# A change to a kernel

A Trainium2 kernel in raw Bass. Each change is traced through the code before it is run; then its result is given, and at the end why.

## The inputs

The reference program's inputs, by name, type and shape:

~~~text
x: float32 [8, 56, 128]
ctx_1024: float32 [8, 1500, 128]
L0_xattn_sa_ln_g: float32 [128]
L0_xattn_sa_ln_b: float32 [128]
L0_xattn_sa_in_w: float32 [384, 128]
L0_xattn_sa_in_b: float32 [384]
L0_xattn_sa_out_w: float32 [128, 128]
L0_xattn_sa_out_b: float32 [128]
L0_xattn_ca_q_ln_g: float32 [128]
L0_xattn_ca_q_ln_b: float32 [128]
L0_xattn_ca_kv_ln_g: float32 [128]
L0_xattn_ca_kv_ln_b: float32 [128]
L0_xattn_ca_in_w: float32 [384, 128]
L0_xattn_ca_in_b: float32 [384]
L0_xattn_ca_out_w: float32 [128, 128]
L0_xattn_ca_out_b: float32 [128]
L0_xattn_moe_ln_g: float32 [128]
L0_xattn_moe_ln_b: float32 [128]
L0_xattn_router_w: float32 [8, 128]
L0_xattn_router_b: float32 [8]
L0_xattn_e_fc1_w: float32 [8, 512, 128]
L0_xattn_e_fc1_b: float32 [8, 512]
L0_xattn_e_fc2_w: float32 [8, 128, 512]
L0_xattn_e_fc2_b: float32 [8, 128]
L1_xattn_Wq: float32 [128, 128]
L1_xattn_bq: float32 [128]
L1_xattn_Wk: float32 [128, 128]
L1_xattn_bk: float32 [128]
L1_xattn_Wv: float32 [128, 128]
L1_xattn_bv: float32 [128]
L1_xattn_Wo: float32 [128, 128]
L1_xattn_bo: float32 [128]
L1_xattn_ln_gamma: float32 [128]
L1_xattn_ln_beta: float32 [128]
~~~

## The kernel

This version passes the check below. Parts that the changes do not touch are left out, as marked.

~~~python
from contextlib import ExitStack
import numpy as np
import concourse.bass as bass
from concourse import mybir
ALU = mybir.AluOpType
ACT = mybir.ActivationFunctionType
AX = mybir.AxisListType
F32 = mybir.dt.float32
BF16 = mybir.dt.bfloat16
B, L, D, T = 8, 56, 128, 1500
H, DH = 16, 8
E, DFF = 8, 512
EPS = 1e-5
N = B * L
TT, TP = 4, 112
# ... lines 16 to 35 left out
CPE = DFF // D
WB = 3
N_LN = 5
RB0, TRI0 = 3 * D, 3 * D + E
K_STEP, BACK_STEP, V_STEP, MX_STEP, FORTH_STEP, CTX_STEP = 0, 3, 4, 6, 7, STEPS - 3
def tiles_of_step():
    per = (3, 3, 3, 2, 2, 2, 2, 1, 1, 1, 2, 2)
    at = [sum(per[:k]) for k in range(STEPS + 1)]
    assert at[-1] == TILES and at[MX_STEP] >= TILES // 2
    return [range(at[k], at[k + 1]) for k in range(STEPS)]
# ... lines 46 to 52 stand in the diff
        self.par = c % 2
        self.u = c if it is None else it * 2 + c
    def __add__(self, d):
        return Unit(self.s, self.it, self.c + d)
    def exists(self):
        return self.it is not None or 0 <= self.c < B
    def count(self, per, off):
        base = (B * self.s + self.c) * per + off
        return base if self.it is None else self.it * (2 * per) + base
    def pass_par_count(self, per, off):
        base = self.c // 2 * per + off
        return base if self.it is None else self.it * per + base
    def par_count(self, per, off):
        base = (B // 2 * self.s + self.c // 2) * per + off
        return base if self.it is None else self.it * per + base
def wait(eng, sem, value):
    if not isinstance(value, int) or value > 0:
        eng.wait_ge(sem, value)
def run_windows(eng, s, window):
    window(Unit(s, None, 0))
    with eng.Fori(0, 2) as it:
        window(Unit(s, it, 1))
        window(Unit(s, it, 2))
    for u in range(5, B):
        window(Unit(s, None, u))
def build_kernel(nc, x_in, ctx_in, ctxT_in, watt_in, vec_in, rows_in, rwT_in, w1T_in, w2T_in, b2_in,
                 ident_in, mask_in, out):
    with ExitStack() as ctx:
        def sb(name, shape, dt=F32):
            return ctx.enter_context(nc.sbuf_tensor(name, shape, dt))
        def sem(name):
            return ctx.enter_context(nc.semaphore(name))
        ST = ctx.enter_context(nc.psum_tensor("ST", [128, 2, 2, 512], F32))
        SM = ctx.enter_context(nc.psum_tensor("SM", [128, 2, 512], F32))
        PO = ctx.enter_context(nc.psum_tensor("PO", [128, 512], F32))
        MI = ctx.enter_context(nc.psum_tensor("MI", [128, 512], F32))
        MX = [ST[0:MROWS * 4, k % 2, 0, 4 * PC:4 * PC + L].bitcast(BF16) for k in (MX_STEP, 1)]
        OT = ST[:, FORTH_STEP % 2, 1, 4 * PC:4 * PC + L]
        ident = sb("ident", [128, 128])
        identb = sb("identb", [128, 128], BF16)
        vec = sb("vec", [128, 3 * WB + 2 * N_LN + E * CPE])
        rows = sb("rows", [TP, 3 * D + E + E * E])
        watt = sb("watt", [128, 3, 4, 128])
        rwT = sb("rwT", [128, E])
        b2 = sb("b2", [E, 128])
        xt = sb("xt", [TP, TT, D])
        xn = sb("xn", [TP, TT, D])
        hT = sb("hT", [128, N])
        xstat = sb("xstat", [TP, TT, 6])
        xmv = sb("xmv", [TP, TT, 2])
        xvar = sb("xvar", [TP, TT])
# ... lines 104 to 109 stand in the diff
        qall = sb("qall", [SROWS, PAIRS, N], BF16)
        qst = [sb(f"qst{i}", [KROWS, PAIRS, PC], BF16) for i in range(2)]
        kf = sb("kf", [128, T])
        kr = sb("kr", [128, T])
        ksplit = [sb(f"ksplit{i}", [128, 3, T], BF16) for i in range(2)]
        kst = [sb(f"kst{i}", [KROWS, PAIRS, TPAD], BF16) for i in range(2)]
        cx = [sb(f"cx{i}", [KC, NCH, D]) for i in range(2)]
# ... lines 117 to 126 left out
        attnT = sb("attnT", [128, N])
# ... lines 128 to 132 left out
        q_sa, k_sa = qf, qr
# ... lines 134 to 142 left out
        lg = sb("lg", [TP, TT, E])
        cmp = qbd[0:TP].rearrange("p s h q -> p (s h q)")[:, 0:2 * TT * E * E].rearrange(
            "p (s t e f) -> p s t e f", s=2, t=TT, e=E)
        rank = sb("rank", [TP, TT, E])
        top = sb("top", [TP, 3, TT])
        gates = sb("gates", [TP, TT, E])
        gT = sb("gT", [E, N])
        moe = sb("moe", [128, 4 * DFF + CPE * N])
        w1s = [moe[:, DFF * i:DFF * (i + 1)] for i in range(2)]
        w2s = [moe[:, DFF * (2 + i):DFF * (3 + i)].rearrange("f (c d) -> f c d", d=D) for i in range(2)]
        h1 = moe[:, 4 * DFF:].rearrange("f (c n) -> f c n", c=CPE)
        def tile_bank(j, banks):
            if j % banks < banks - 2:
                return ST[0:PC, 1, j % banks, 0:THIRD]
            return SM[0:PC, j % 2, 0:THIRD]
        def bias_q(layer):
            return vec[:, WB * layer:WB * layer + 1]
# ... lines 160 to 163 left out
        def ln_vec(n, which):
            at = 3 * WB + 2 * n + which
            return vec[:, at:at + 1]
        LN_SA, LN_CAQ, LN_CAKV, LN_MOE, LN_L1 = range(N_LN)
        X_LN = (LN_SA, LN_CAQ, LN_MOE, LN_L1)
        B1_AT = 3 * WB + 2 * N_LN
        ld_mask = sem("ld_mask")
        ld_x, ld_vec, ld_w, ld_ones = sem("ld_x"), sem("ld_vec"), sem("ld_w"), sem("ld_ones")
        ld_ctx = [sem(f"ld_ctx{i}") for i in range(2)]
        ld_xT = [sem(f"ld_xT{i}") for i in range(2)]
        ld_exp = [sem(f"ld_exp{i}") for i in range(2)]
        padded, v_ones = sem("padded"), sem("v_ones")
        identb_ready = sem("identb_ready")
        xstat_ready, xmv_ready, xvar_ready, xrstd_ready, xn_ready = (
            sem("xstat_ready"), sem("xmv_ready"), sem("xvar_ready"), sem("xrstd_ready"), sem("xn_ready"))
        lnt_full, hT_ready, qp_full, qf_ready, qp_read, qr_ready, q2_ready, qsplit_ready = (
# ... lines 180 to 186 stand in the diff
        sa_exp, sa_tp_full, sa_pt, sa_pv, sa_po, sa_pot, sa_rden, sa_norm, sa_ont, sa_att = (
            sem("sa_exp"), sem("sa_tp_full"), sem("sa_pt"), sem("sa_pv"), sem("sa_po"), sem("sa_pot"),
            sem("sa_rden"), sem("sa_norm"), sem("sa_ont"), sem("sa_att"))
        wabs_ready, gam_full, gam_ready, thr_ready, tern1, tern2, tern3, wq_ready = (
            sem("wabs_ready"), sem("gam_full"), sem("gam_ready"), sem("thr_ready"), sem("tern1"), sem("tern2"),
            sem("tern3"), sem("wq_ready"))
        cstat_ready, cmv_ready, cvar_ready, crstd_ready, cn_ready = (
            sem("cstat_ready"), sem("cmv_ready"), sem("cvar_ready"), sem("crstd_ready"), sem("cn_ready"))
        xt_full, xt_evac, kp_full, k_evac, kr_done, k2_done, k3_done, vp_full, v_evac = (
            sem("xt_full"), sem("xt_evac"), sem("kp_full"), sem("k_evac"), sem("kr_done"), sem("k2_done"),
            sem("k3_done"), sem("vp_full"), sem("v_evac"))
        kst_loaded = [[sem(f"kst_loaded{h}{p}") for p in range(2)] for h in range(2)]
        qst_ready, sm_full, sm_red, nmx_ready, m1_ready, mparts_ready, mx_full, mx_evac = (
            sem("qst_ready"), sem("sm_full"), sem("sm_red"), sem("nmx_ready"), sem("m1_ready"),
            sem("mparts_ready"), sem("mx_full"), sem("mx_evac"))
        shift_loaded = [[sem(f"shift_loaded{h}{p}") for p in range(2)] for h in range(2)]
        st_full, exp_done, pv_done, po_evac, pot_full, rden_ready, norm_done, ont_full, ont_evac = (
            sem("st_full"), sem("exp_done"), sem("pv_done"), sem("po_evac"), sem("pot_full"),
            sem("rden_ready"), sem("norm_done"), sem("ont_full"), sem("ont_evac"))
        rt_full, lg_ready, cmp_ready, rank_ready, top_ready, gexp_in, gexp_done, gate_step, gates_ready = (
            sem("rt_full"), sem("lg_ready"), sem("cmp_ready"), sem("rank_ready"), sem("top_ready"),
            sem("gexp_in"), sem("gexp_done"), sem("gate_step"), sem("gates_ready"))
        gt_full, gT_ready, b2_full, b2_added = sem("gt_full"), sem("gT_ready"), sem("b2_full"), sem("b2_added")
        fc1_full, gelu_done, fc2_step, expert_added = (
            sem("fc1_full"), sem("gelu_done"), sem("fc2_step"), sem("expert_added"))
        stored = sem("stored")
        block = ctx.enter_context(nc.Block())
        @block.sync
        def _(sp):
            sp.dma_start(xt[:], x_in.rearrange("(t p) d -> p t d", p=TP)).then_inc(ld_x, 16)
            sp.dma_start(ident[:], ident_in).then_inc(ld_x, 16)
            sp.dma_start(vec[:], vec_in).then_inc(ld_vec, 16)
            sp.dma_start(watt[:], watt_in.rearrange("l w i o -> i l w o")).then_inc(ld_w, 16)
# ... lines 220 to 228 left out
            load_ctx(Unit(0, None, 0))
            load_ctx(Unit(0, None, 1))
            sp.dma_start(mask[:], mask_in).then_inc(ld_mask, 16)
            sp.dma_start(rows[:], rows_in.partition_broadcast(TP)).then_inc(ld_vec, 16)
            sp.dma_start(rwT[:], rwT_in).then_inc(ld_vec, 16)
# ... lines 234 to 237 left out
            def load_qall(n):
                sp.wait_ge(qsplit_ready, n + 1)
                for t in range(TERMS):
                    sp.dma_start(qall[t * PR:(t + 1) * PR], qsplit[:, Q_PART[t], :]).then_inc(qall_loaded, 16)
            sp.wait_ge(padded, 1)
            for stack in kst:
                width = stack.shape[2]
                sp.dma_start(stack[SROWS:KROWS], ones_rows[:, 0:width].unsqueeze(1).broadcast_to(
# ... lines 246 to 259 left out
            def window(n):
                if n.s == 0 and (n + 3).exists():
                    load_ctx(n + 3)
                if (n + 1).exists():
                    restack(n + 1, 1)
                shift(n, 1)
                if (n + 2).exists():
                    restack(n + 2, 0)
                if (n + 1).exists():
                    shift(n + 1, 0)
                if n.s == 1 and (n + 3).exists():
                    load_xT(n + 3)
            u0, u1 = Unit(0, None, 0), Unit(0, None, 1)
            load_ctx(Unit(0, None, 2))
            restack(u0, 0)
            restack(u0, 1)
# ... lines 276 to 279 left out
            shift(u0, 0)
            run_windows(sp, 0, window)
            v0 = Unit(1, None, 0)
            load_xT(v0)
            load_xT(v0 + 1)
            restack(v0, 0)
            restack(v0, 1)
# ... lines 287 to 295 left out
            load_xT(v0 + 2)
            restack(v0 + 1, 0)
            shift(v0, 0)
            run_windows(sp, 1, window)
            sp.wait_ge(x_added, 3)
            sp.dma_start(out.rearrange("(t p) d -> p t d", p=TP), xt[:]).then_inc(stored, 16)
            sp.wait_ge(stored, 16)
        @block.gpsimd
        def _(pool):
# ... lines 305 to 310 stand in the diff
            def spread_q(b):
                pool.wait_ge(sa_q, 1)
                wait(pool, sa_sm_full, b - 1)
                nc.gpsimd.tensor_tensor(
                    qbd[:, b % 2], q_sa[:, L * b:L * (b + 1)].unsqueeze(1).broadcast_to([128, H, L]),
                    mask[:, 0:H].unsqueeze(2).broadcast_to([128, H, L]), ALU.mult).then_inc(sa_qbd, 1)
            def token_rstd(n):
                pool.wait_ge(xvar_ready, n + 1)
                nc.gpsimd.tensor_tensor(xrstd[:], xvar[:], half_neg[0:TP, 0:TT], ALU.pow).then_inc(xrstd_ready, 1)
# ... lines 320 to 322 left out
            def k_rest(n, i):
                wait(pool, k3_done, n.count(3, i - 2))
                pool.wait_ge(k_evac, n.count(6, 2 * i + 2))
# ... lines 326 to 341 left out
            def window(n):
                ln_unit = n + 3 if n.s == 0 and (n + 3).exists() else None
                if (n + 2).exists():
# ... lines 345 to 347 left out
            u0, u1 = Unit(0, None, 0), Unit(0, None, 1)
# ... lines 349 to 351 left out
            for i in range(SA_STEPS):
                if i + 2 < B:
                    spread_q(i + 2)
                if i == 0:
                    ctx_rstd(u0)
                if i == 3:
                    ctx_rstd(u1)
                if i == 8:
                    ctx_rstd(u0 + 2)
                for kind, unit, third in SA_PIECES.get(i - 1, ()):
                    if kind == "k":
                        k_rest(u0, third)
                for kind, unit, third in SA_PIECES.get(i - 3, ()):
                    if kind == "k":
                        k_third_part(u0, third)
# ... lines 367 to 370 left out
            v0 = Unit(1, None, 0)
# ... lines 372 to 376 left out
        def _(act):
# ... lines 378 to 385 left out
            def evac_xT(n, thirds=range(3)):
                for i in thirds:
                    act.wait_ge(xt_full, n.count(3, i + 1))
                    if i == 0 and (n.it is not None or n.c >= 2):
                        act.wait_ge(vp_full, (n + -2).count(3, 3))
                    nc.scalar.activation(xT[n.par][:, THIRD * i:THIRD * (i + 1)], MI[:, 0:THIRD], ACT.Identity,
                                         bias=ln_vec(LN_CAKV, 1), scale=ln_vec(LN_CAKV, 0)).then_inc(xt_evac, 1)
            def evac_k(n, i):
# ... lines 394 to 399 left out
                nc.scalar.activation(kf[:, c], MI[:, 0:THIRD], ACT.Identity, bias=bias_k(n.s + 1)).then_inc(k_evac, 1)
                nc.scalar.activation(ksplit[n.par][:, 0, c], MI[:, 0:THIRD], ACT.Identity,
                                     bias=bias_k(n.s + 1)).then_inc(k_evac, 1)
            def evac_v(n, i):
                act.wait_ge(vp_full, n.count(3, i + 1))
                if i == 0:
                    if n.s == 0 and n.it is None and n.c < 2:
                        act.wait_ge(v_ones, 1)
                    else:
                        act.wait_ge(pv_done, (n + -2).count(STEPS, STEPS))
                dst = vaug[n.par][:, CPT * i:CPT * (i + 1), 0:H * VW].rearrange(
                    "k b (h c) -> k b h c", c=VW)[:, :, :, 0:DH]
                nc.scalar.activation(dst, MI[0:KC, :].rearrange("k (b h c) -> k b h c", b=CPT, c=DH),
                                     ACT.Copy).then_inc(v_evac, 1)
            def evac_mx(n, half):
                act.wait_ge(mx_full, n.count(2, half + 1))
                prev = n + -1
                if n.s or n.it is not None or n.c >= 1:
                    act.wait_ge(shift_loaded[half][prev.par], prev.par_count(16, 16))
                nc.scalar.activation(mrow[:, half, :], MX[half], ACT.Copy
                                     ).then_inc(mx_evac, 1)
# ... lines 421 to 425 left out
            def evac_po(n):
                act.wait_ge(pv_done, n.count(STEPS, STEPS))
                nc.scalar.activation(po[:], PO[:, 0:2 * PC], ACT.Copy).then_inc(po_evac, 1)
            def evac_on(n):
                act.wait_ge(ld_vec, 64)
                act.wait_ge(ont_full, n.count(1, 1))
                nc.scalar.activation(attnT[:, bass.ds(n.u * L, L)], OT, ACT.Identity,
                                     bias=bias_v(n.s + 1)).then_inc(ont_evac, 1)
            def window(n):
                for k in range(STEPS):
                    if k == 1:
                        evac_mx(n, 1)
                    if k == MX_STEP and (n + 1).exists():
                        evac_mx(n + 1, 0)
                    if k == FORTH_STEP and (n + -1).exists():
                        evac_on(n + -1)
                    exp_step(n, k)
                    if k == 0 and (n + -1).exists():
                        evac_po(n + -1)
                    if 0 <= k - K_STEP < 3 and (n + 2).exists():
                        evac_k(n + 2, k - K_STEP)
                    if 0 <= k - V_STEP < 3 and (n + 1).exists():
# ... lines 448 to 453 stand in the diff
                evac_on(last)
            act.wait_ge(ld_vec, 64)
            act.wait_ge(sa_kp_full, 1)
            nc.scalar.activation(k_sa[:], PO[:, 0:N], ACT.Identity, bias=bias_k(0)).then_inc(sa_k, 1)
            evac_sa_v()
            u0, u1 = Unit(0, None, 0), Unit(0, None, 1)
            def evac_piece(kind, unit, third):
# ... lines 461 to 470 stand in the diff
                    evac_piece(*pieces[0])
                if 0 <= i - 4 < B:
                    b = i - 4
                    act.wait_ge(sa_ont, b + 1)
                    nc.scalar.activation(attnT[:, L * b:L * (b + 1)], ST[:, (i - 1) % 2, 1, 4 * PC:4 * PC + L],
# ... lines 476 to 484 left out
                if 0 <= i - 2 < B:
                    b = i - 2
                    act.wait_ge(sa_pv, b + 1)
                    wait(act, sa_pot, b)
                    nc.scalar.activation(po[:], PO[:, 0:2 * PC], ACT.Copy).then_inc(sa_po, 1)
                if len(pieces) > 1:
                    evac_piece(*pieces[1])
# ... lines 492 to 498 stand in the diff
            for i in range(3):
                evac_k(v0, i)
            act.wait_ge(gexp_in, 1)
            nc.scalar.activation(gates[:], lg[:], ACT.Exp).then_inc(gexp_done, 1)
            def gelus(it):
                for i in range(2 * CPE):
                    act.wait_ge(ld_vec, 64)
                    act.wait_ge(fc1_full, it * (2 * CPE) + (i + 1))
                    if not isinstance(it, int) or i >= CPE:
                        act.wait_ge(fc2_step, it * (2 * CPE) + (i + 1 - CPE))
                    c = i % CPE
                    nc.scalar.activation(h1[:, c], ST[:, c // 2, c % 2, 0:N], ACT.Gelu,
                                         bias=vec[:, bass.ds(it * (2 * CPE) + (B1_AT + i), 1)]).then_inc(gelu_done, 1)
            gelus(0)
# ... lines 513 to 522 stand in the diff
        def _(dve):
            def token_ln(n):
                if n == 0:
                    dve.wait_ge(ld_x, 32)
                elif n == 3:
                    dve.wait_ge(expert_added, E)
                else:
                    dve.wait_ge(x_added, n)
                for t in range(TT):
                    last = nc.vector.bn_stats(xstat[:, t], xt[:, t])
                last.then_inc(xstat_ready, 1)
                dve.wait_ge(xstat_ready, n + 1)
                for t in range(TT):
# ... lines 536 to 538 left out
                nc.vector.tensor_scalar(xvar[:], xmv[:, :, 1], EPS, None, ALU.add).then_inc(xvar_ready, 1)
                dve.wait_ge(xrstd_ready, n + 1)
                for t in range(TT):
                    last = nc.vector.tensor_scalar(xn[:, t], xt[:, t], xmv[:, t, 0:1], xrstd[:, t:t + 1],
                                                   ALU.subtract, ALU.mult)
                last.then_inc(xn_ready, 1)
            def token_gain(n):
# ... lines 546 to 559 stand in the diff
                dve.wait_ge(qr_ready, n + 1)
                nc.vector.tensor_copy(qsplit[:, 1], qr[:]).then_inc(q2_ready, 1)
                dve.wait_ge(q2_ready, n + 1)
                nc.vector.tensor_tensor(qsplit[:, 2], qr[:], qsplit[:, 1], ALU.subtract).then_inc(qsplit_ready, 1)
# ... lines 564 to 570 left out
            def ctx_aggregate(n):
# ... lines 572 to 575 left out
                nc.vector.tensor_scalar(cvar[:], cmv[:, :, 1], EPS, None, ALU.add).then_inc(cvar_ready, 1)
# ... lines 577 to 612 left out
            def normalise(bank, full, rden_sem, done, full_at, rden_at, par):
# ... lines 614 to 617 left out
                nc.vector.tensor_tensor(on[:, par], heads[:, :, 0:DH],
                                        rden[:].unsqueeze(2).broadcast_to([L, H, DH]), ALU.mult).then_inc(done, 1)
            def normalise_unit(n):
                normalise(MI, pot_full, rden_ready, norm_done, n.count(1, 1), n.count(1, 1), n.par)
# ... lines 622 to 631 stand in the diff
                if not nxt.exists():
                    max_parts(n, 1)
                for k in range(STEPS):
                    if nxt.exists():
                        first, rest = STEP_TILES[k][0], STEP_TILES[k][1:]
                        if k == 5 and ln_unit is not None:
                            dve.wait_ge(cstat_ready, ln_unit.count(1, 1))
                        reduce_tile(nxt, first)
                        if k == 0:
                            max_parts(n, 1)
                    if k == BACK_STEP and (n + -1).exists():
                        normalise_unit(n + -1)
                    if nxt.exists():
                        if k == STEPS - 1 and k_unit.exists():
                            place_q(k_unit)
                        for j in rest:
                            reduce_tile(nxt, j)
                        if TILES // 2 - 1 in STEP_TILES[k]:
                            max_parts(nxt, 0)
                    if 0 <= k - K_STEP - 1 < 3 and k_unit.exists():
                        k_second_part(k_unit, k - K_STEP - 1)
# ... lines 653 to 660 left out
            u0, u1 = Unit(0, None, 0), Unit(0, None, 1)
# ... lines 662 to 665 left out
            ctx_stats(u0, every)
            token_gain(0)
            nc.vector.tensor_copy(identb[:], ident[:]).then_inc(identb_ready, 1)
            dve.wait_ge(ld_mask, 16)
            dve.wait_ge(sa_qp_full, 1)
            nc.vector.tensor_scalar(q_sa[:], MI[:, 0:N], bias_q(0), None, ALU.add).then_inc(sa_q, 1)
            dve.wait_ge(cstat_ready, u0.count(1, 1))
            ctx_aggregate(u0)
            nc.vector.tensor_reduce(wabs[:], watt[:, 2], AX.X, ALU.add, apply_absolute_value=True
                                    ).then_inc(wabs_ready, 1)
            for i in range(SA_STEPS):
                if i < B:
                    dve.wait_ge(sa_sm_full, i + 1)
                    wait(dve, sa_sub, i)
                    scores = SM[0:PC, 0, 0:N].rearrange("q (p k) -> q p k", p=PAIRS)
# ... lines 681 to 683 left out
                    nc.vector.tensor_tensor(p_sa[:, i % 2], scores,
                                            nmx_sa[:].unsqueeze(2).broadcast_to([PC, PAIRS, L]), ALU.add
                                            ).then_inc(sa_sub, 1)
                if 0 <= i - 3 < B:
                    normalise(SM[:, 1], sa_pot, sa_rden, sa_norm, i - 2, i - 2, (i - 3) % 2)
                for kind, unit, third in SA_PIECES.get(i - 2, ()):
                    if kind == "k":
                        k_second_part(u0, third)
                if i == 0:
                    dve.wait_ge(gam_full, 1)
                    nc.vector.tensor_copy(gam[:], MI[:, 0:4]).then_inc(gam_ready, 1)
                    ctx_normalise(u0, (0, 1))
                if i == 1:
                    ctx_normalise(u0, (2,))
# ... lines 698 to 705 left out
                if i == 6:
                    ctx_stats(u0 + 2, every)
                if i == 7:
                    dve.wait_ge(cstat_ready, (u0 + 2).count(1, 1))
                    ctx_aggregate(u0 + 2)
                if i in (9, 10, 11):
                    ctx_normalise(u0 + 2, (i - 9,))
# ... lines 713 to 717 left out
            nc.vector.tensor_scalar(thr[:, 0], gam[:], EPS, 0.5, ALU.add, ALU.mult)
            nc.vector.tensor_scalar(thr[:, 1], gam[:], EPS, -0.5, ALU.add, ALU.mult).then_inc(thr_ready, 1)
            dve.wait_ge(thr_ready, 1)
            for w in range(4):
                nc.vector.tensor_scalar(wt[:, 0, w], watt[:, 2, w], thr[:, 0, w:w + 1], None, ALU.is_gt)
                last = nc.vector.tensor_scalar(wt[:, 1, w], watt[:, 2, w], thr[:, 1, w:w + 1], None, ALU.is_lt)
# ... lines 724 to 727 left out
            for w in range(4):
                last = nc.vector.scalar_tensor_tensor(out=wt[:, 1, w], in0=wt[:, 0, w], scalar=gam[:, w:w + 1],
                                                      in1=watt[:, 2, w], op0=ALU.mult, op1=ALU.subtract)
            last.then_inc(tern3, 1)
            dve.wait_ge(tern3, 1)
            nc.vector.tensor_tensor(watt[:, 2], watt[:, 2], wt[:, 1], ALU.add).then_inc(wq_ready, 1)
            def start_pass(s):
                first = Unit(s, None, 0)
                place_q(first)
                place_q(first + 1)
                for j in range(TILES):
                    reduce_tile(first, j, banks=4)
                    if j in (1, 4, 7):
                        k_second_part(first + 1, j // 3)
                    if j == TILES // 2 + 1:
                        max_parts(first, 0)
            def finish_pass(s):
                normalise_unit(Unit(s, None, B - 1))
                add_projection(s + 1)
            start_pass(0)
            run_windows(dve, 0, window)
            finish_pass(0)
            v0 = Unit(1, None, 0)
            token_ln(2)
# ... lines 752 to 758 stand in the diff
            other = lg[:].unsqueeze(2).broadcast_to([TP, TT, E, E])
            tri = rows[:, TRI0:TRI0 + E * E].unsqueeze(1).broadcast_to([TP, TT, E * E])
            nc.vector.tensor_tensor(cmp[:, 0], other, mine, ALU.is_gt)
            nc.vector.tensor_tensor(cmp[:, 1], other, mine, ALU.is_equal)
            nc.vector.tensor_reduce(top[:, 0], lg[:], AX.X, ALU.max).then_inc(cmp_ready, 1)
# ... lines 764 to 768 left out
            nc.vector.tensor_tensor(both, both, eq, ALU.add).then_inc(cmp_ready, 1)
            dve.wait_ge(cmp_ready, 3)
            nc.vector.tensor_reduce(rank[:], cmp[:, 0], AX.X, ALU.add)
            nc.vector.tensor_tensor(lg[:], lg[:], top[:, 0].unsqueeze(2).broadcast_to([TP, TT, E]), ALU.subtract
# ... lines 773 to 779 left out
            nc.vector.tensor_reduce(top[:, 1], gates[:], AX.X, ALU.add).then_inc(gate_step, 1)
# ... lines 781 to 783 left out
            nc.vector.tensor_tensor(gates[:], gates[:], top[:, 2].unsqueeze(2).broadcast_to([TP, TT, E]), ALU.mult
                                    ).then_inc(gates_ready, 1)
            for i in range(3):
                k_second_part(v0, i)
            def add_experts(it):
                for j in range(2):
                    dve.wait_ge(fc2_step, it * (2 * CPE) + (j + 1) * CPE)
                    wait(dve, expert_added, it * 2 + j)
                    for t in range(TT):
                        last = nc.vector.scalar_tensor_tensor(
                            out=xt[:, t], in0=SM[0:TP, j, D * t:D * (t + 1)], scalar=gates[:, t, bass.ds(it * 2 + j, 1)],
                            in1=xt[:, t], op0=ALU.mult, op1=ALU.add)
# ... lines 796 to 798 left out
            nc.vector.tensor_copy(gT[:], MI[0:E, 0:N]).then_inc(gT_ready, 1)
            dve.wait_ge(b2_full, 1)
            dve.wait_ge(expert_added, 2)
            nc.vector.tensor_tensor(xt[:], xt[:], MI[0:TP, :].rearrange("p (t d) -> p t d", t=TT), ALU.add
                                    ).then_inc(b2_added, 1)
            dve.wait_ge(b2_added, 1)
            with dve.Fori(1, E // 2) as it:
# ... lines 806 to 811 left out
            finish_pass(1)
        @block.tensor
        def _(pe):
            mm = nc.tensor.matmul
# ... lines 816 to 837 stand in the diff
                pe.wait_ge(cn_ready, n.count(3, i + 1))
                for c in range(CPT):
                    last = nc.tensor.transpose(MI[:, KC * c:KC * (c + 1)], cx[n.par][:, CPT * i + c],
                                               ident[0:KC, 0:KC])
                last.then_inc(xt_full, 1)
                return xt_evac, n.count(3, i + 1)
            def project_k(n, i, prev):
                misc_free(prev)
                if n.s == 0:
                    pe.wait_ge(xt_evac, n.count(3, i + 1))
                else:
                    pe.wait_ge(ld_xT[n.par], n.pass_par_count(16, 16))
                mm(MI[:, 0:THIRD], watt[:, n.s + 1, 1], xT[n.par][:, THIRD * i:THIRD * (i + 1)],
                   start=True, stop=True).then_inc(kp_full, 1)
                return k_evac, n.count(6, 2 * i + 2)
            def project_v(n, i, prev):
                misc_free(prev)
                if i == 0 and n.s == 0:
                    pe.wait_ge(xt_evac, n.count(3, 3))
                for c in range(CPT):
                    at = KC * (CPT * i + c)
                    last = mm(MI[0:KC, D * c:D * (c + 1)], xT[n.par][:, at:at + KC], watt[:, n.s + 1, 2],
                              start=True, stop=True)
                last.then_inc(vp_full, 1)
                return v_evac, n.count(3, i + 1)
# ... lines 863 to 866 left out
            def transpose_po(bank):
                for half in range(2):
                    for hh in range(2):
                        at = 256 * half + (128 - VW) * hh
                        last = mm(bank[0:L, at:at + 128], po[:, PC * half + L * hh:PC * half + L * (hh + 1)],
                                  ident[:], start=True, stop=True, skip_group_check=True)
                return last
            def output_back(n, prev):
                misc_free(prev)
                pe.wait_ge(po_evac, n.count(1, 1))
                transpose_po(MI).then_inc(pot_full, 1)
                return norm_done, n.count(1, 1)
            def output_forth(n):
                pe.wait_ge(norm_done, n.count(1, 1))
                mm(OT, on[:, n.par].rearrange("q h d -> q (h d)"), ident[0:L, 0:L], start=True, stop=True
                   ).then_inc(ont_full, 1)
            def scores(n, k):
# ... lines 884 to 887 left out
                for cc in range(2):
                    at = KC * (2 * (k % HSTEP) + cc)
                    for p in range(4):
                        last = mm(ST[:, k % 2, cc, PC * p:PC * (p + 1)], kst[n.par][:, 4 * half + p, at:at + 128],
# ... lines 892 to 895 left out
                if k == MX_STEP and (n + 1).exists():
                    transpose_max(n + 1, 0)
                if k == FORTH_STEP and (n + -1).exists():
                    output_forth(n + -1)
            def max_tile(n, j, banks=2):
# ... lines 901 to 907 left out
                mm(tile_bank(j, banks), qst[n.par][0:SROWS, j // 3], kst[n.par][0:SROWS, j // 3, at:at + THIRD],
                   start=True, stop=True).then_inc(sm_full, 1)
            def values(n, k):
# ... lines 911 to 914 left out
                if k < HSTEP:
                    pe.wait_ge(v_evac, n.count(3, (2 * k + 1) // CPT + 1))
                for cc in range(2):
                    c = 2 * (k % HSTEP) + cc
                    for p in range(4):
                        at = 2 * VW * (4 * half + p)
                        last = mm(PO[32 * p:32 * p + 32, PC * half:PC * (half + 1)], vaug[n.par][:, c, at:at + 32],
                                  PT[0:KC, k % 2, cc, PC * p:PC * (p + 1)], start=(k == 0 and cc == 0),
                                  stop=(k % HSTEP == HSTEP - 1 and cc == 1), skip_group_check=True)
                last.then_inc(pv_done, 1)
            def window(n):
# ... lines 926 to 932 stand in the diff
                    prev = (v_evac, n.count(3, 3))
                for k in range(STEPS):
                    scores(n, k)
                    tiles = list(STEP_TILES[k]) if nxt.exists() else []
                    if tiles:
                        max_tile(nxt, tiles[0])
                    if k:
                        values(n, k - 1)
                    elif prv.exists():
                        values(prv, STEPS - 1)
                    for j in tiles[1:-1]:
                        max_tile(nxt, j)
                    if 0 <= k - K_STEP < 3 and k_unit.exists():
                        prev = project_k(k_unit, k - K_STEP, prev)
                    if k == BACK_STEP and prv.exists():
                        prev = output_back(prv, prev)
                    if 0 <= k - V_STEP < 3 and nxt.exists():
                        prev = project_v(nxt, k - V_STEP, prev)
                    if 0 <= k - CTX_STEP < 3 and ln_unit is not None:
                        prev = transpose_ctx(ln_unit, k - CTX_STEP, prev)
                    if len(tiles) > 1:
                        max_tile(nxt, tiles[-1])
# ... lines 955 to 961 stand in the diff
            mm(PO[:, 0:N], watt[:, 0, 1], hT[:], start=True, stop=True).then_inc(sa_kp_full, 1)
            for i in range(2):
                for c in range(4):
                    b = 4 * i + c
                    last = mm(ST[0:L, 0, i, D * c:D * (c + 1)], hT[:, L * b:L * (b + 1)], watt[:, 0, 2],
# ... lines 967 to 971 left out
            mm(MI[:, 0:4], mean_w[:], wabs[:], start=True, stop=True).then_inc(gam_full, 1)
            prev = (gam_ready, 1)
            def piece(kind, unit, third, prev):
# ... lines 975 to 983 stand in the diff
                    pe.wait_ge(sa_qbd, i + 1)
                    if i == 0:
                        pe.wait_ge(sa_k, 1)
                    wait(pe, sa_sub, i)
                    for p in range(PAIRS):
                        last = mm(SM[0:PC, 0, L * p:L * (p + 1)],
# ... lines 990 to 994 left out
                if 0 <= i - 1 < B:
# ... lines 996 to 1000 left out
                    for p in range(PAIRS):
                        last = nc.tensor.transpose(ST[0:L, b % 2, p // 4, PC * (p % 4):PC * (p % 4 + 1)],
                                                   p_sa[:, b % 2, p], ident[0:PC, 0:PC])
                    last.then_inc(sa_tp_full, 1)
                if 0 <= i - 4 < B:
# ... lines 1006 to 1010 left out
                    nc.tensor.transpose(ST[:, (i - 1) % 2, 1, 4 * PC:4 * PC + L],
                                        on[:, b % 2].rearrange("q h d -> q (h d)"), ident[0:L, 0:L]
                                        ).then_inc(sa_ont, 1)
                if 0 <= i - 2 < B:
# ... lines 1015 to 1019 left out
                    for p in range(PAIRS):
                        half, q = p // 4, p % 4
                        last = mm(PO[32 * q:32 * q + 32, PC * half:PC * (half + 1)],
# ... lines 1023 to 1027 left out
                    prev = piece(*pieces[1], prev)
                if 0 <= i - 3 < B:
                    b = i - 3
                    pe.wait_ge(sa_po, b + 1)
                    wait(pe, sa_norm, b)
                    transpose_po(SM[:, 1]).then_inc(sa_pot, 1)
# ... lines 1034 to 1049 stand in the diff
                last = Unit(s, None, B - 1)
                values(last, STEPS - 1)
# ... lines 1052 to 1058 stand in the diff
            v0 = Unit(1, None, 0)
# ... lines 1060 to 1071 stand in the diff
                    if c == 0:
                        pe.wait_ge(ld_exp[j], it * 32 + 32)
                    if not isinstance(it, int) or i >= CPE:
                        pe.wait_ge(gelu_done, it * (2 * CPE) + (i + 1 - CPE))
                    mm(ST[:, c // 2, c % 2, 0:N], w1s[j][:, D * c:D * (c + 1)], hT[:], start=True, stop=True
                       ).then_inc(fc1_full, 1)
# ... lines 1078 to 1083 stand in the diff
                        last = mm(SM[0:TP, j, D * t:D * (t + 1)], h1[:, c, TP * t:TP * (t + 1)], w2s[j][:, c],
                                  start=(c == 0 and t == 0), stop=(c == CPE - 1), skip_group_check=True)
                    last.then_inc(fc2_step, 1)
                fc1(0)
# ... lines 1088 to 1092 left out
            misc_free(prev)
            pe.wait_ge(gates_ready, 1)
            for t in range(TT):
                last = nc.tensor.transpose(MI[0:E, TP * t:TP * (t + 1)], gates[:, t], ident[0:TP, 0:TP])
            last.then_inc(gt_full, 1)
            pe.wait_ge(gT_ready, 1)
            for t in range(TT):
                last = mm(MI[0:TP, D * t:D * (t + 1)], gT[:, TP * t:TP * (t + 1)], b2[:], start=True, stop=True)
            last.then_inc(b2_full, 1)
# ... lines 1102 to 1114 stand in the diff
def _orders():
    n = np.arange(D)
    q_order = (n % PAIRS) * PR + n // PAIRS
    k_order = ((n // 64) * 4 + n % 4) * PR + n % 64 // 4
# ... lines 1119 to 1121 left out
def kernel(**inputs):
# ... lines 1123 to 1126 left out
    n = np.arange(D)
# ... lines 1128 to 1130 left out
    for p, order in (("L0_xattn_sa_", q_order), ("L0_xattn_ca_", k_order)):
        w, b = a[p + "in_w"], a[p + "in_b"]
        weights.append(attention(w[:D], w[D:2 * D], w[2 * D:], a[p + "out_w"], order))
        columns += [b[:D][q_order], b[D:2 * D][order], b[2 * D:][o_order]]
# ... lines 1135 to 1140 left out
    columns += list(a["L0_xattn_e_fc1_b"].reshape(E * CPE, D))
    before = np.tril(np.ones((E, E), np.float32), -1)
    arrays = {
        "x": a["x"].reshape(N, D),
        "ctx": a["ctx_1024"],
        "ctxT": a["ctx_1024"].transpose(0, 2, 1),
        "watt": np.stack(weights),
        "vec": np.stack(columns, axis=1),
        "rows": np.concatenate([a["L0_xattn_sa_out_b"], a["L0_xattn_ca_out_b"], a["L1_xattn_bo"],
                                a["L0_xattn_router_b"], before.reshape(-1)]),
        "rwT": a["L0_xattn_router_w"].T,
        "w1T": a["L0_xattn_e_fc1_w"].transpose(0, 2, 1),
        "w2T": a["L0_xattn_e_fc2_w"].transpose(0, 2, 1).reshape(E, CPE, D, D).transpose(0, 2, 1, 3),
        "b2": a["L0_xattn_e_fc2_b"],
        "ident": np.eye(D, dtype=np.float32),
# ... lines 1156 to 1160 left out
    for name, array in arrays.items():
        feeds[f"in_{name}"] = np.ascontiguousarray(array)
        args.append(nc.dram_tensor(f"in_{name}", array.shape, F32, kind="ExternalInput").ap())
    args.append(nc.dram_tensor("out_x", (N, D), F32, kind="ExternalOutput").ap())
    build_kernel(nc, *args)
    result = _run(nc, [feeds], core_ids=[0])
    return result.results[0]["out_x"].reshape(B, L, D)
~~~

## The check

Each version is built for the chip and then run in the instruction-level simulator with its race detector on. The run must end, and the outputs must be finite and agree with the reference within bounds. A version can fail by a data race, a semaphore race, a deadlock, NaN or inf, wrong values, a read of memory that it has not written, or a refusal by the build. The simulator fills memory that was never written with NaN and refuses most reads of bytes that still belong to an earlier tile.

## Change 1, to the kernel above

~~~diff
--- before.py
+++ after.py
@@ -46,7 +46,7 @@
 STEP_TILES = tiles_of_step()
 SA_STEPS = B + 4
 SA_PIECES = {1: (("t", 0, 0), ("t", 0, 1)), 2: (("t", 0, 2), ("k", 0, 0)), 3: (("k", 0, 1), ("k", 0, 2)),
-             4: (("v", 0, 0), ("v", 0, 1)), 5: (("v", 0, 2), ("t", 1, 0)), 6: (("t", 1, 1),), 7: (("t", 1, 2),)}
+             5: (("t", 1, 0),), 6: (("t", 1, 1),), 7: (("t", 1, 2),)}
 class Unit:
     def __init__(self, s, it, c):
         self.s, self.it, self.c = s, it, c
@@ -104,6 +104,7 @@
         xrstd = sb("xrstd", [TP, TT])
         half_neg = sb("half_neg", [128, 16])
         ones_rows = sb("ones_rows", [MROWS, TPAD], BF16)
+        ones_row = sb("ones_row", [1, TP])
         qf = sb("qf", [128, N])
         qr = sb("qr", [128, N])
         qsplit = sb("qsplit", [128, 3, N], BF16)
@@ -180,7 +181,7 @@
             sem("lnt_full"), sem("hT_ready"), sem("qp_full"), sem("qf_ready"), sem("qp_read"),
             sem("qr_ready"), sem("q2_ready"), sem("qsplit_ready"))
         qall_loaded = sem("qall_loaded")
-        op_full, x_proj, x_added = sem("op_full"), sem("x_proj"), sem("x_added")
+        op_full, x_added = sem("op_full"), sem("x_added")
         sa_qp_full, sa_q, sa_kp_full, sa_k, sa_qbd, sa_vp_full, sa_v_evac, sa_sm_full, sa_max, sa_sub = (
             sem("sa_qp_full"), sem("sa_q"), sem("sa_kp_full"), sem("sa_k"), sem("sa_qbd"), sem("sa_vp_full"),
             sem("sa_v_evac"), sem("sa_sm_full"), sem("sa_max"), sem("sa_sub"))
@@ -305,6 +306,7 @@
             nc.gpsimd.memset(half_neg[:], -0.5)
             nc.gpsimd.memset(mean_w[:], 1.0 / (D * D))
             nc.gpsimd.memset(ones_rows[:], 1.0)
+            nc.gpsimd.memset(ones_row[:], 1.0)
             for s in range(2):
                 last = nc.gpsimd.memset(kst[s][0:SROWS, :, T:TPAD], 0.0)
             last.then_inc(padded, 1)
@@ -448,6 +450,12 @@
                         evac_v(n + 1, k - V_STEP)
                     if 0 <= k - CTX_STEP < 3 and n.s == 0 and (n + 3).exists():
                         evac_xT(n + 3, (k - CTX_STEP,))
+            def start_pass(s):
+                first = Unit(s, None, 0)
+                evac_v(first, 0)
+                evac_v(first, 1)
+                evac_mx(first, 0)
+                evac_v(first, 2)
             def finish_pass(s):
                 last = Unit(s, None, B - 1)
                 evac_po(last)
@@ -461,10 +469,8 @@
                 n = Unit(0, None, unit)
                 if kind == "t":
                     evac_xT(n, (third,))
-                elif kind == "k":
+                else:
                     evac_k(n, third)
-                else:
-                    evac_v(n, third)
             for i in range(SA_STEPS):
                 pieces = SA_PIECES.get(i, ())
                 if pieces:
@@ -492,7 +498,7 @@
             evac_xT(u0 + 2)
             for i in range(3):
                 evac_k(u1, i)
-            evac_mx(u0, 0)
+            start_pass(0)
             run_windows(act, 0, window)
             finish_pass(0)
             v0 = Unit(1, None, 0)
@@ -513,10 +519,8 @@
             with act.Fori(1, E // 2) as it:
                 gelus(it)
             for i in range(3):
-                evac_v(v0, i)
-            for i in range(3):
                 evac_k(v0 + 1, i)
-            evac_mx(v0, 0)
+            start_pass(1)
             run_windows(act, 1, window)
             finish_pass(1)
         @block.vector
@@ -546,14 +550,14 @@
                 dve.wait_ge(lnt_full, n + 1)
                 if n == 0:
                     dve.wait_ge(ld_vec, 64)
-                nc.vector.tensor_scalar(hT[:], MI[:, 0:N], ln_vec(X_LN[n], 0), ln_vec(X_LN[n], 1),
+                nc.vector.tensor_scalar(hT[:], SM[:, 0, 0:N], ln_vec(X_LN[n], 0), ln_vec(X_LN[n], 1),
                                         ALU.mult, ALU.add).then_inc(hT_ready, 1)
             def split_q(n):
                 dve.wait_ge(qp_full, n + 1)
                 if n:
                     dve.wait_ge(qall_loaded, 16 * TERMS * n)
-                nc.vector.tensor_scalar(qf[:], MI[:, 0:N], bias_q(n + 1), None, ALU.add).then_inc(qf_ready, 1)
-                nc.vector.tensor_scalar(qsplit[:, 0], MI[:, 0:N], bias_q(n + 1), None, ALU.add).then_inc(qp_read, 1)
+                nc.vector.tensor_scalar(qf[:], SM[:, 0, 0:N], bias_q(n + 1), None, ALU.add).then_inc(qf_ready, 1)
+                nc.vector.tensor_scalar(qsplit[:, 0], SM[:, 0, 0:N], bias_q(n + 1), None, ALU.add).then_inc(qp_read, 1)
                 dve.wait_ge(qf_ready, n + 1)
                 dve.wait_ge(qp_read, n + 1)
                 nc.vector.tensor_tensor(qr[:], qf[:], qsplit[:, 0], ALU.subtract).then_inc(qr_ready, 1)
@@ -622,10 +626,7 @@
             def add_projection(n):
                 dve.wait_ge(op_full, n + 1)
                 nc.vector.tensor_tensor(xt[:], xt[:], PO[0:TP, :].rearrange("p (t d) -> p t d", t=TT), ALU.add
-                                        ).then_inc(x_proj, 1)
-                dve.wait_ge(x_proj, n + 1)
-                bo = rows[:, D * n:D * (n + 1)].unsqueeze(1).broadcast_to([TP, TT, D])
-                nc.vector.tensor_tensor(xt[:], xt[:], bo, ALU.add).then_inc(x_added, 1)
+                                        ).then_inc(x_added, 1)
             def window(n):
                 nxt, k_unit = n + 1, n + 2
                 ln_unit = n + 3 if n.s == 0 and (n + 3).exists() else None
@@ -752,7 +753,7 @@
             token_gain(2)
             dve.wait_ge(rt_full, 1)
             rb = rows[:, RB0:RB0 + E].unsqueeze(1).broadcast_to([TP, TT, E])
-            nc.vector.tensor_tensor(lg[:], MI[0:TP, 0:TT * E].rearrange("p (t e) -> p t e", t=TT), rb, ALU.add
+            nc.vector.tensor_tensor(lg[:], SM[0:TP, 1, 0:TT * E].rearrange("p (t e) -> p t e", t=TT), rb, ALU.add
                                     ).then_inc(lg_ready, 1)
             dve.wait_ge(lg_ready, 1)
             mine = lg[:].unsqueeze(3).broadcast_to([TP, TT, E, E])
@@ -816,22 +817,20 @@
             def misc_free(prev):
                 if prev is not None:
                     pe.wait_ge(*prev)
-            def transpose_tokens(n, prev):
-                misc_free(prev)
+            def transpose_tokens(n):
                 pe.wait_ge(xn_ready, n + 1)
                 for t in range(TT):
-                    last = nc.tensor.transpose(MI[:, TP * t:TP * (t + 1)], xn[:, t], ident[0:TP, 0:TP])
+                    last = nc.tensor.transpose(SM[:, 0, TP * t:TP * (t + 1)], xn[:, t], ident[0:TP, 0:TP])
                 last.then_inc(lnt_full, 1)
-                return hT_ready, n + 1
             def project_q(n, ln):
                 pe.wait_ge(hT_ready, ln + 1)
-                mm(MI[:, 0:N], watt[:, n + 1, 0], hT[:], start=True, stop=True).then_inc(qp_full, 1)
-                return qp_read, n + 1
+                mm(SM[:, 0, 0:N], watt[:, n + 1, 0], hT[:], start=True, stop=True).then_inc(qp_full, 1)
             def project_out(n, done):
                 pe.wait_ge(*done)
                 for t in range(TT):
-                    last = mm(PO[0:TP, D * t:D * (t + 1)], attnT[:, TP * t:TP * (t + 1)], watt[:, n, 3],
-                              start=True, stop=True)
+                    tile = PO[0:TP, D * t:D * (t + 1)]
+                    mm(tile, attnT[:, TP * t:TP * (t + 1)], watt[:, n, 3], start=True, stop=False)
+                    last = mm(tile, ones_row[:], rows[0:1, D * n:D * (n + 1)], start=False, stop=True)
                 last.then_inc(op_full, 1)
             def transpose_ctx(n, i, prev):
                 misc_free(prev)
@@ -926,7 +925,7 @@
                 nxt, k_unit, prv = n + 1, n + 2, n + -1
                 ln_unit = n + 3 if n.s == 0 and (n + 3).exists() else None
                 if not prv.exists():
-                    prev = (k_evac, nxt.count(6, 6))
+                    prev = (v_evac, n.count(3, 3))
                 elif n.s == 0 and k_unit.exists():
                     prev = (xt_evac, k_unit.count(3, 3))
                 else:
@@ -955,7 +954,7 @@
                 return prev
             u0, u1 = Unit(0, None, 0), Unit(0, None, 1)
             pe.wait_ge(ld_x, 32)
-            prev = transpose_tokens(0, None)
+            transpose_tokens(0)
             pe.wait_ge(ld_w, 16)
             pe.wait_ge(hT_ready, 1)
             mm(MI[:, 0:N], watt[:, 0, 0], hT[:], start=True, stop=True).then_inc(sa_qp_full, 1)
@@ -975,9 +974,7 @@
                 n = Unit(0, None, unit)
                 if kind == "t":
                     return transpose_ctx(n, third, prev)
-                if kind == "k":
-                    return project_k(n, third, prev)
-                return project_v(n, third, prev)
+                return project_k(n, third, prev)
             for i in range(SA_STEPS):
                 pieces = SA_PIECES.get(i, ())
                 if i < B:
@@ -1034,16 +1031,18 @@
             project_out(0, (sa_att, B))
             for i in range(3):
                 prev = transpose_ctx(u0 + 2, i, prev)
-            prev = transpose_tokens(1, prev)
+            transpose_tokens(1)
             pe.wait_ge(padded, 1)
             pe.wait_ge(ld_ones, 32)
-            prev = project_q(0, 1)
+            project_q(0, 1)
             for i in range(3):
                 prev = project_k(u1, i, prev)
-            def start_pass(s):
+            def start_pass(s, prev):
                 first = Unit(s, None, 0)
                 for j in range(TILES):
                     max_tile(first, j, banks=4)
+                    if j in (3, 9, 19):
+                        prev = project_v(first, (3, 9, 19).index(j), prev)
                     if j == TILES // 2 + 4:
                         transpose_max(first, 0)
             def finish_pass(s):
@@ -1052,7 +1051,7 @@
                 prev = output_back(last, (v_evac, last.count(3, 3)))
                 output_forth(last)
                 return prev
-            start_pass(0)
+            start_pass(0, prev)
             run_windows(pe, 0, window)
             prev = finish_pass(0)
             project_out(1, (ont_evac, B))
@@ -1060,12 +1059,10 @@
             pe.wait_ge(wq_ready, 1)
             for i in range(3):
                 prev = project_k(v0, i, prev)
-            prev = transpose_tokens(2, prev)
-            misc_free(prev)
+            transpose_tokens(2)
             for t in range(TT):
-                last = mm(MI[0:TP, E * t:E * (t + 1)], hT[:, TP * t:TP * (t + 1)], rwT[:], start=True, stop=True)
+                last = mm(SM[0:TP, 1, E * t:E * (t + 1)], hT[:, TP * t:TP * (t + 1)], rwT[:], start=True, stop=True)
             last.then_inc(rt_full, 1)
-            prev = (lg_ready, 1)
             def experts(it):
                 def fc1(i):
                     j, c = i // CPE, i % CPE
@@ -1078,6 +1075,8 @@
                 def fc2(i):
                     j, c = i // CPE, i % CPE
                     pe.wait_ge(gelu_done, it * (2 * CPE) + (i + 1))
+                    if i == 0 and isinstance(it, int):
+                        pe.wait_ge(lg_ready, 1)
                     if c == 0 and not isinstance(it, int):
                         pe.wait_ge(expert_added, it * 2 + (j - 1))
                     for t in range(TT):
@@ -1102,13 +1101,11 @@
             with pe.Fori(1, E // 2) as it:
                 experts(it)
             prev = (b2_added, 1)
-            for i in range(3):
-                prev = project_v(v0, i, prev)
-            prev = transpose_tokens(3, prev)
-            prev = project_q(1, 3)
+            transpose_tokens(3)
+            project_q(1, 3)
             for i in range(3):
                 prev = project_k(v0 + 1, i, prev)
-            start_pass(1)
+            start_pass(1, prev)
             run_windows(pe, 1, window)
             prev = finish_pass(1)
             project_out(2, (ont_evac, 2 * B))
~~~

### Trace

1. Hunks in diff order.
 - SA_PIECES: the "v" entries go; steps 4 and 5 lose them, and ("t",1,0) stays at 5.
 - `ones_row` [1, TP] is added, with a Pool memset ahead of `padded`.
 - `x_proj` is dropped. `add_projection` is now one add, and the bias goes through PE.
 - ACT gets `start_pass`, with evac_v 0, 1, evac_mx, evac_v 2. It replaces `evac_mx(u0, 0)` and, in pass 1, the earlier three evac_v.
 - `hT`, `qf` and `qsplit` read SM bank 0 instead of MI. The router sum reads SM bank 1.
 - PE `transpose_tokens`/`project_q` write SM bank 0 and have no misc_free.
 - `project_out` accumulates `ones_row` times `rows`.
 - The window's first `prev` is `(v_evac, n.count(3, 3))`.
 - PE `start_pass` runs project_v at j = 3, 9, 19.
 - fc2 gains a wait on `lg_ready`. The three project_v of v0 leave the expert tail.

2. New operand, `ones_row`. Stationary is [1,112] and moving is `rows[0:1, D*n:D*(n+1)]` [1,128], both SBUF F32 starting at partition 0. The output [112,128] lies within PO's 512 columns. Each tile opens with start=True and closes with start=False. The bank-wide bit clear of the next tile's start comes after the earlier tile has finished both matmuls, so no partial sum is lost. The operands are legal.

3. Who orders `rows` and `ones_row` before PE reads them? `rows` is loaded under `ld_vec`. DVE `token_gain(0)` waits 64 before `hT_ready`, on which PE waits. `ones_row` is written by Pool before `spread_q`, whose `sa_qbd` PE waits on. Every Q7 core takes its share of the instructions in turn, and the increment needs all eight, so the earlier memset is complete. Closed.

4. SM bank 0 without misc_free. `transpose_tokens(0)` is its first use. The next write is SA scores after `sa_qbd`, and Pool gates that by `sa_q`, which DVE signals after its hT read. `transpose_tokens(1)` waits `xn_ready` 2, issued on DVE after the last SA score reads and after `x_added`. `project_q` waits on `hT_ready`. Token transposes 2 and 3 likewise follow DVE's pass reductions and, for 3, `expert_added` of E. No open overlap is printed here.

5. Router in SM bank 1. The old protection of lg was `prev = (lg_ready, 1)`. fc2(0) now waits `lg_ready` 1 at i == 0 of the static trip, before either j = 0 or j = 1 writes SM. The dynamic trips come later on the same queue. Closed.

6. Order of the V pieces inside `start_pass`. `tiles_of_step` gives per summing to 24, so TILES is 24 and transpose_max falls at j = 16. PE order is V0 (3), V1 (9), max (16), V2 (19). ACT order is V0, V1, evac_mx, V2. These agree. For s = 0 the counts of v_evac are 1, 2, 3. The window then starts from 3, and for s = 1 from 27, which is 8·3 + 3. Agreement again.

7. What depended on the old position of project_v(u0)? Its signal is `vp_full`, and the printed waiters are `evac_v` and `evac_xT`. The latter reads:
 `if i == 0 and (n.it is not None or n.c >= 2): act.wait_ge(vp_full, (n + -2).count(3, 3))`.
 That guards xT[par] against being overwritten while V of the unit two back is still to be projected.
 Question: does any call reach this before the moved project_v?

8. ACT queue before the first window: the SA loop, then `evac_xT(u0 + 2)`, then evac_k(u1, 0..2), then `start_pass(0)`. For u0 + 2, it is None and c = 2, so the condition holds. (u0+2) + -2 is Unit(0, None, 0), whose count(3, 3) is (8·0+0)·3+3 = 3. ACT therefore waits for vp_full >= 3 before its first third.

9. PE queue over the same stretch: SA loop, `project_out(0, ...)`, `for i in range(3): prev = transpose_ctx(u0 + 2, i, prev)`, `transpose_tokens(1)`, `project_q(0, 1)`, project_k(u1, 0..2), then `start_pass(0, prev)`. Only inside that last call does project_v(first, ...) run, at j = 3, 9, 19.
 - The increment `last.then_inc(vp_full, 1)` sits in project_v alone. The name `sa_vp_full` is a separate semaphore.
 - In the SA loop `piece` now maps everything but "t" to project_k, and SA_PIECES has only "t" and "k". So vp_full is 0 when the loop ends.
 - Before the change, steps 4 and 5 gave the three increments.

10. Following values by hand. The SA pieces supply xt_evac 3 for u0 and 3 for u1, so 6. evac_xT on u1 has c = 1 and skips the vp wait.
 - PE transpose_ctx(u0+2, 0) waits for its prev and cn_ready, transposes, and raises xt_full to 7. It returns `(xt_evac, count(3, 1))` = 7.
 - ACT sees xt_full >= 7 and then stops at vp_full >= 3, with value 0.
 - PE transpose_ctx(u0+2, 1) starts with misc_free: `pe.wait_ge(xt_evac, 7)`, value 6.
 - ACT's increment to 7 is behind the vp wait, and PE's vp increments are behind the xt wait.
 Both queues are stuck.

11. Can something outside break the cycle? An unseen line could in principle raise vp_full, but evac_v compares it with exactly count(3, i+1) per unit. The three for u0 are the three project_v calls. DVE, Pool and SP printed code never touch it. PE's queue can pull weight loads ahead, but matmuls stay in program order, so project_v cannot overtake the blocked transpose.

12. Pass 1 for completeness. evac_v(v0, 0) waits pv_done (8−2)·12+12 = 84, already reached. ACT's evac_k(v0+1) precedes V on both queues. SP's `load_xT(v0 + 2)` has its body left out, so its dependence on vp_full is undecided; the earlier stop makes it moot.

13. Weighing. Operand legality, the SM moves and the bias matmul hold in the printed lines. The certain fault is the PE–ACT cycle at the second third of transpose_ctx(u0 + 2), met before the first cross-attention window on every schedule. No memory access goes wrong on the printed path before that point. The forecast is a hang.

Verdict before the run: it deadlocks (chance of passing: 3 in 100).

### Result

The version deadlocked.

~~~text
DeadlockException: Deadlock detected!
simulate(): machine quiescent with 12 timeline(s) still parked — deadlock:
  Core 0: ACT waits for PE, PE waits for ACT.
  The program has branches, so an instruction said to be still to come may never run.
  Core 0: ACT is stuck at I-906 (Activation, kernel.py:393): vp_full (Sem170) is 0 and must be >= 3. PE I-4365 (Matmult, kernel.py:858) would add 1, but comes 31 instructions after I-4325, where PE is stuck; 35 more instructions would add to it.
  Core 0: PE is stuck at I-4325 (EventSemaphore, just before kernel.py:839): xt_evac (Sem164) is 6 and must be >= 7. ACT I-906 (Activation, kernel.py:393) would add 1, but ACT is stuck at it; 11 more instructions would add to it.
  Core 0: PL is stuck at I-535 (TensorTensor, kernel.py:329): k_evac (Sem166) is 6 and must be >= 8. ACT I-913 (Activation, kernel.py:402) would add 1, but comes 4 
~~~

## Trying a fix

Step 10 found it: ACT's `vp_full` is 0 of 3, PE's `xt_evac` 6 of 7. Pool's `k_evac` 6 of 8 follows; its line is cut. Both queues must place the `u0 + 2` transposes after V of `u0`, and the first window must then wait for `xt_evac` 9.

~~~diff
--- before.py
+++ after.py
@@ -496,8 +496,8 @@
                 if len(pieces) > 1:
                     evac_piece(*pieces[1])
-            evac_xT(u0 + 2)
             for i in range(3):
                 evac_k(u1, i)
             start_pass(0)
+            evac_xT(u0 + 2)
             run_windows(act, 0, window)
             finish_pass(0)
@@ -925,5 +925,5 @@
                 nxt, k_unit, prv = n + 1, n + 2, n + -1
                 ln_unit = n + 3 if n.s == 0 and (n + 3).exists() else None
-                if not prv.exists():
+                if n.s == 1 and not prv.exists():
                     prev = (v_evac, n.count(3, 3))
                 elif n.s == 0 and k_unit.exists():
@@ -1030,6 +1030,4 @@
                     transpose_po(SM[:, 1]).then_inc(sa_pot, 1)
             project_out(0, (sa_att, B))
-            for i in range(3):
-                prev = transpose_ctx(u0 + 2, i, prev)
             transpose_tokens(1)
             pe.wait_ge(padded, 1)
@@ -1046,4 +1044,5 @@
                     if j == TILES // 2 + 4:
                         transpose_max(first, 0)
+                return prev
             def finish_pass(s):
                 last = Unit(s, None, B - 1)
@@ -1052,5 +1051,7 @@
                 output_forth(last)
                 return prev
-            start_pass(0, prev)
+            prev = start_pass(0, prev)
+            for i in range(3):
+                prev = transpose_ctx(u0 + 2, i, prev)
             run_windows(pe, 0, window)
             prev = finish_pass(0)
~~~

PE raises `vp_full` to 3 before the moved transposes, and ACT drains V before `evac_xT(u0 + 2)`, so the orders agree. The first window of pass 0 takes the `xt_evac` branch with count 9; pass 1 keeps `v_evac` 27. K of `u1` now follows `xt_evac` 6. The remaining risk is a left-out wait, likely in a context load or in pass 1, that the first deadlock hid. No storage is added. Chance of passing: 85 in 100.

The patched version failed with a data race.

~~~text
RaceCondition: Single-core race (core 0)
WRITE(hT) without proper synchronization with prior op READ(hT) which is PE instruction #2281, but this WRITE is only synchronized with PE instructions through #2275.
Prior Instruction I-6524 :  PE Matmult out=[dt.float32@ST_set+512:[[2048, 128], [1, 448]]] in=[dt.float32@hT_set:[[448, 128], [1, 448]], dt.float32@moe_set+128:[[3840, 128], [1, 128]]] start_tensor_calc=True stop_tensor_calc=True tile_size=(128, 128) tile_position=(0, 0)  update:S[fc1_full]++1
[cut]
~~~

### A second try, on top of the first

The first deadlock is gone and a second fault that it hid now shows. PE #2281 is a matmul of `fc1` for c = 1: it reads `hT` and `moe` from column 128 and writes the ST slot at 512. Two instructions of `fc1`, four of the router and four transposes put the last transpose of `transpose_tokens(2)` at #2275, so the racing write is most likely that of `token_gain(2)`, which waited only for `lnt_full` 3. The old helper returned `(hT_ready, n + 1)`, and the removed `misc_free(prev)` before the router waited for it. Without it the router and `fc1` read `hT` unordered with DVE. A repair has to wait for `hT_ready` 3 before the router, which covers both. The other transposes keep explicit `hT_ready` waits before their readers. The message is cut after the prior instruction.

~~~diff
--- before.py
+++ after.py
@@ -1062,4 +1062,5 @@
                 prev = project_k(v0, i, prev)
             transpose_tokens(2)
+            pe.wait_ge(hT_ready, 3)
             for t in range(TT):
                 last = mm(SM[0:TP, 1, E * t:E * (t + 1)], hT[:, TP * t:TP * (t + 1)], rwT[:], start=True, stop=True)
~~~

`token_gain(2)` supplies the third increment of `hT_ready` and needs only `lnt_full` 3, which PE has issued before the new wait, so no cycle arises. The router and all `fc1` reads of `hT` then follow the write, and the DVE read of SM bank 0 precedes `fc2`. `token_gain(3)` follows the fourth transposes, issued after `fc1`. What remains is a later fault in pass 1 that the race hid, such as a left-out dependence on the moved V pieces. Chance of passing: 87 in 100.

The patched version passed the check.

The pass bears out both repairs together: the V pieces stay in `start_pass`, and the `hT_ready` wait restores an order that the change had removed. The last two runs differ only in the `hT_ready` wait, so the pass tests that line by itself; the five hunks of the first try were run only together. The message of the race is cut before it names the writing instruction; that it is in `token_gain(2)` is read from the code and fits the pass. The first try was wrong to say that the remaining risk was a left-out wait: the missing wait belonged before the router, in lines that the diff of change 1 prints. The patch cures both faults, but the patched version was not run on a chip. It gives up the place of the `u0 + 2` transposes ahead of `start_pass(0)`: they now follow all of its max tiles. No further place to mend shows in the printed lines.

## Why change 1 failed

Two in-order queues stop when each awaited increment sits behind the other's wait; this rule comes from the code and the message. Before the change the V pieces in `SA_PIECES` ran ahead of the wait for them. The Trainium skill's page on debugging hangs names unsatisfiable semaphore waits as a cause, so a chip would hang too (not run).

The second fault has its own rule: a read on one engine of what another engine writes must be ordered after that write, by a wait that covers it directly or through other waits. A `prev` value passed to `misc_free` can guard an operand as well as a bank. Moving the router to another bank made the bank wait needless, but not the wait for its operand.

The trace in hindsight. The forecast of a deadlock was right, by the right cause; steps 8 to 10 decided it.

Step 13 is false where it says that the SM moves "hold in the printed lines"; what it says of the bias matmul is true. Change 1 deleted the `misc_free(prev)` that carried `(hT_ready, 3)` to the router. Step 1 listed the missing `misc_free` of `transpose_tokens` and `project_q` but not this one, and step 5 checked only `lg_ready`. The first try's run showed this second fault as a race on `hT`.

Step 12 left the dependence of `load_xT(v0 + 2)` on `vp_full` undecided. The patched version ran to the end with V of `v0` inside `start_pass(1)`, so whatever wait stands there does not block that order.

To carry over. When work that increments a semaphore is moved later on one engine, look up every waiter on that semaphore and replay both queues with values up to the new place. When a `prev` return value is dropped, check whether its wait also guarded an operand, as `hT_ready` did for `hT`.
